# A change to a kernel

A Trainium2 kernel in raw Bass for eight cores. Each change is traced through the code before it is run; then its result is given, and at the end why.

## The inputs

The reference program's inputs, by name, type and shape, before any split over the cores:

~~~text
x: float32 [2, 1024, 256]
cond_1024: float32 [2, 256]
L0_cond_wi: float32 [256, 256]
L0_cond_ni: float32 [256]
L0_cond_wf: float32 [256, 256]
L0_cond_nf: float32 [256]
L0_cond_wg: float32 [256, 256]
L0_cond_ng: float32 [256]
L0_cond_wo: float32 [256, 256]
L0_cond_no_: float32 [256]
L0_cond_gn: float32 [256]
L0_cond_wm1: float32 [2048, 256]
L0_cond_nm1: float32 [256]
L0_cond_wm2: float32 [256, 1024]
L0_cond_nm2: float32 [1024]
L0_cond_wa0: float32 [256, 256]
L0_cond_na0: float32 [256]
L0_cond_wa1: float32 [1792, 256]
L0_cond_na1: float32 [256]
L0_cond_wa2: float32 [256, 896]
L0_cond_na2: float32 [896]
L0_cond_wa3: float32 [1536, 256]
L0_cond_ba3: float32 [1536]
L0_cond_na3: float32 [256]
L0_cond_wr: float32 [1536]
L0_cond_wa4: float32 [1536, 1536]
L0_cond_ba4: float32 [1536]
L0_cond_na4: float32 [1536]
L1_cond_Wqkv: float32 [256, 768]
L1_cond_bqkv: float32 [768]
L1_cond_Wproj: float32 [256, 256]
L1_cond_bproj: float32 [256]
L1_cond_W1: float32 [256, 1024]
L1_cond_b1: float32 [1024]
L1_cond_W2: float32 [1024, 256]
L1_cond_b2: float32 [256]
L1_cond_Wt: float32 [256, 1536]
L1_cond_bt: float32 [1536]
L1_cond_g1: float32 [256]
L1_cond_be1: float32 [256]
L1_cond_g2: float32 [256]
L1_cond_be2: float32 [256]
L2_cond_g1: float32 [256]
L2_cond_w_ada1: float32 [512, 256]
L2_cond_b_ada1: float32 [512]
L2_cond_w_qkv: float32 [768, 256]
L2_cond_b_qkv: float32 [768]
L2_cond_w_proj: float32 [256, 256]
L2_cond_b_proj: float32 [256]
L2_cond_g2: float32 [256]
L2_cond_w_ada2: float32 [512, 256]
L2_cond_b_ada2: float32 [512]
L2_cond_w_fc1: float32 [1024, 256]
L2_cond_b_fc1: float32 [1024]
L2_cond_w_fc2: float32 [256, 1024]
L2_cond_b_fc2: float32 [256]
L3_cond_norm1_w: float32 [256]
L3_cond_film1_w: float32 [256, 512]
L3_cond_film1_b: float32 [512]
L3_cond_q_w: float32 [256, 256]
L3_cond_q_b: float32 [256]
L3_cond_k_w: float32 [256, 256]
L3_cond_k_b: float32 [256]
L3_cond_v_w: float32 [256, 256]
L3_cond_v_b: float32 [256]
L3_cond_proj_w: float32 [256, 256]
L3_cond_proj_b: float32 [256]
L3_cond_norm2_w: float32 [256]
L3_cond_film2_w: float32 [256, 512]
L3_cond_film2_b: float32 [512]
L3_cond_mlp_w1: float32 [256, 1024]
L3_cond_mlp_b1: float32 [1024]
L3_cond_mlp_w2: float32 [1024, 256]
L3_cond_mlp_b2: float32 [256]
~~~

## The kernel

This version passes the check below. Parts that the changes do not touch are left out, as marked.

~~~python
from contextlib import ExitStack
import numpy as np
import concourse.bass as bass
from concourse import mybir
F32 = mybir.dt.float32
BF16 = mybir.dt.bfloat16
ACT = mybir.ActivationFunctionType
ALU = mybir.AluOpType
AX = mybir.AxisListType
NCORES, BATCHES = 8, 2
GROUP = NCORES // BATCHES
P = 128
B, L, D = 1, 1024, 256
# ... lines 14 to 17 left out
TB = L // P
# ... lines 19 to 23 left out
H, HD = 16, 16
HG = 4
NG = B * H // HG
OUT6 = 6 * D
ADA_H = 64 * ((int(D * 4.0 * 2 / 3) + 255) // 64)
BANK = 512
MAGIC = 1.5 * 2.0 ** 23
def ranges(items):
    at, out = 0, {}
# ... lines 33 to 64 left out
STACKS = 3
# ... lines 66 to 76 left out
        self.sem, self.base = sem, 0
    def upto(self, n):
        return self.sem, self.base + n
# ... lines 80 to 87 left out
    def close(self, **reached):
        for n, k in reached.items():
            self._all[n].base += k
class Chain:
    def __init__(self, count):
        self.sem, self.n = count.sem, 0
    def mark(self, ins):
        ins.then_inc(self.sem, 1)
        self.n += 1
    def settle(self, eng):
        eng.wait_ge(self.sem, self.n)
# ... lines 99 to 112 left out
        self.whole, self.at = whole, 0
# ... lines 114 to 131 left out
def condition(nc, m, S, io):
# ... lines 133 to 154 left out
    KO = OUT6 // P
    col, ada_cols, cst = a.f32(KO), a.f32(3, KO), a.f32(32)
# ... lines 157 to 165 left out
    above, below = spare[0], spare[1]
# ... lines 167 to 175 left out
        at, n = VECS[name]
        return io["vecs"][at:at + n].partition_broadcast(B)
    def part(name):
        at, n = ADA[name]
# ... lines 180 to 208 left out
    with nc.Block() as block:
# ... lines 210 to 271 left out
        def _(act):
# ... lines 273 to 280 left out
            def big_sum(at, arrived, j, cols):
                act.wait_ge(*arrived.upto(16))
                act.wait_ge(*absum.upto(len(SMALL) + at))
                nc.scalar.activation(junk_big[:, 0:cols.stop - cols.start], big[j][:, cols], ACT.Abs,
                                     accum_out=absums[:, 8 + at:9 + at]).then_inc(absum.sem, 1)
# ... lines 286 to 425 left out
        def _(dve):
            mark, settle, link = dve_chain.mark, lambda: dve_chain.settle(dve), lambda i: dve_chain.link(dve, i)
# ... lines 428 to 593 left out
    S.close(rows_in=16, w_absum=len(W0_GATES), w_sums_mm=1, w_shifted=len(W0_GATES))
class RestWeights:
# ... lines 596 to 605 left out
        at, n = W0_RAW[name], W0[name][1]
        return self.m.arena[:, at:at + n]
    def magnitudes(self, act):
        for n, (i, at) in enumerate(self.parts):
# ... lines 610 to 616 left out
        for n, (i, at) in enumerate(self.parts):
# ... lines 618 to 621 left out
        ch, mean = self.m.dve_chain, self.m.wmean
# ... lines 623 to 633 left out
        self.nc.scalar.activation(w, w, ACT.Copy, scale=self.scale[:, i:i + 1], bias=MAGIC).then_inc(self.shifted.sem, 1)
    def signs(self, act, name):
        at, n = W0[name]
        act.wait_ge(*self.shifted.upto(W0_REST.index(name) + 1))
        self.nc.scalar.activation(self.m.w[:, at:at + n], self.raw(name), ACT.Sign, bias=self.m.unshift[:, :]).then_inc(self.ternary.sem, 1)
    def close(self, S):
        S.close(w_absum=len(self.parts), w_sums_mm=1, w_scales=1, w_shifted=len(W0_REST))
class LaterParams:
    PARTS = [("Wt", 0), ("Wt", 1), ("Wt", 2), ("film1", 0), ("film2", 0), ("ada1", 0), ("ada2", 0)]
    def __init__(self, nc, m, S, io, a):
# ... lines 644 to 647 left out
        two = lambda ap: ap.rearrange("b (i d) -> b i d", i=2)
        at = B * PMAX * D
# ... lines 650 to 657 left out
        at, n = COND[name]
# ... lines 659 to 672 left out
        at, n = COND[f"ada{i + 1}"]
# ... lines 674 to 684 left out
        ch = self.m.dve_chain
# ... lines 686 to 729 left out
    def read_row(self, act, j, bank):
# ... lines 731 to 733 left out
        for h, (to, plus) in enumerate(self.targets(j)):
            ins = self.nc.scalar.activation(to, self.m.ps[0:B, bank + h * D:bank + (h + 1) * D], ACT.Copy, scale=scale, bias=plus)
        ins.then_inc(self.read.sem, 1)
    def v(self, name, n=1):
        at, size = VECS[name]
# ... lines 739 to 742 left out
        mark, link = self.m.pool_chain.mark, lambda ins: self.m.pool_chain.link(pool, ins)
# ... lines 744 to 760 left out
    def done(self, pool):
        self.m.pool_chain.settle(pool)
        pool.memset(self.small[0:B, 15:16], 0.0).then_inc(self.step.sem, 1)
    def close(self, S):
        S.close(params_out=16)
# ... lines 766 to 769 left out
    at, n = PARAMS[f"L{layer}"]
# ... lines 771 to 781 left out
    at = PARAMS[f"L{layer}"][0]
# ... lines 783 to 786 left out
    for name, done in zip(WL, raw_in):
        at, n = WL[name]
        sp.dma_start(raw[:, at:at + n], io[f"w{layer}"][:, at:at + n]).then_inc(done.sem, 16)
def hgrn_gates(nc, m, S, g, io):
# ... lines 791 to 801 left out
    ch = m.dve_chain
    BESIDE = 3
    REST_SUMS = 5 * BANK
    FILLS = [("rows", n) for n in range(6)] + [("row", j) for j in range(BESIDE)] + [("sums", 0)]
# ... lines 806 to 809 left out
    def wait_free(eng, x):
        n = slot_of[x] - 2
        if n >= 0:
            what, j = FILLS[n]
# ... lines 814 to 818 left out
    with nc.Block() as block:
# ... lines 820 to 823 left out
        def _(dve):
            mark, settle, link = ch.mark, lambda: ch.settle(dve), lambda i: ch.link(dve, i)
# ... lines 826 to 902 left out
        def _(pe):
            def turn(c):
# ... lines 905 to 977 left out
    S.close(var_ready=CH, rstd_ready=CH, quant_ready=3 * CH, turned=6 * CH, ints_ready=6 * CH, gates_mm=T,
            gates_read=3 * T, film_ready=CH, weighted=2 * CH)
    rest.close(S)
    return later
def hgrn_scan(nc, m, S, g, later):
    chan_mm, chan_ready, scanned, back_mm, normed, var_ready, rstd_ready = S(
# ... lines 984 to 987 left out
    a.at = 3 * T * D
# ... lines 989 to 993 left out
    a.at = RAW_AT
# ... lines 995 to 998 left out
    ch = m.dve_chain
# ... lines 1000 to 1002 left out
    gn, no = m.srow[:, 3 * D:4 * D], m.srow[:, 4 * D:5 * D]
    with nc.Block() as block:
# ... lines 1005 to 1008 left out
        def _(dve):
            mark, settle, link = ch.mark, lambda: ch.settle(dve), lambda i: ch.link(dve, i)
# ... lines 1011 to 1143 left out
    S.close(chan_mm=4 * CH, chan_ready=4 * CH, scanned=KD * CH, back_mm=CH, normed=CH, var_ready=2 * CH,
            rstd_ready=2 * CH, quant_ready=CH, turned=2 * CH, ints_ready=2 * CH, out_mm=T, out_ready=T - CT, added=CH - 1)
# ... lines 1146 to 1152 left out
        bank = (6 + k) * BANK
# ... lines 1154 to 1168 left out
        at = 2 * BANK + t * D
# ... lines 1170 to 1178 left out
        at = 2 * BANK + t * D
# ... lines 1180 to 1184 left out
    at = VECS[{2: "L2_b_proj", 3: "L3_proj_b"}[layer]][0] - VECS[LAYER_ROWS[layer][0]][0]
# ... lines 1186 to 1198 left out
def residual(pool, m, att, out_ready, added, c, gate):
# ... lines 1200 to 1202 left out
    for t in range(CT):
        ins = pool.tensor_tensor(att[:, p, t, :], att[:, p, t, :], m.param(c * CT // TB, gate), ALU.mult)
        m.pool_chain.mark(ins)
    m.pool_chain.settle(pool)
    for t in range(CT):
        ins = pool.tensor_tensor(x[:, t, :], x[:, t, :], att[:, p, t, :], ALU.add)
# ... lines 1209 to 1215 left out
def ternary_mlp(nc, m, S, io, layer):
# ... lines 1217 to 1224 left out
        at, n = table[name]
# ... lines 1226 to 1232 left out
        at = VECS["L2_vb"][0]
# ... lines 1234 to 1247 left out
    ch = m.dve_chain
# ... lines 1249 to 1270 left out
    with nc.Block() as block:
# ... lines 1272 to 1275 left out
        def _(dve):
            mark, settle, link = ch.mark, lambda: ch.settle(dve), lambda i: ch.link(dve, i)
# ... lines 1278 to 1475 left out
        def _(pe):
            def turn_bank(n, src, done):
# ... lines 1478 to 1482 left out
                mm.then_inc(done.sem, 1)
# ... lines 1484 to 1530 left out
        def _(act):
            load_table(nc, m, act, ACT.Copy)
            def read_bank(dst, n, done, upto):
                act.wait_ge(*done.upto(upto))
                bank = (4 + n % 2) * BANK
                nc.scalar.activation(dst, m.ps[:, bank:bank + BANK], ACT.Copy, bias=-MAGIC).then_inc(ints_ready.sem, 1)
# ... lines 1537 to 1541 left out
            def row_sums(c):
# ... lines 1543 to 1545 left out
                for t in range(CT):
                    nc.scalar.activation(row_squares[:, t, :], u[:, c % 2, t, :], ACT.Square,
                                         accum_out=ss[:, c % 2, t:t + 1]).then_inc(row_ss.sem, 1)
# ... lines 1549 to 1567 left out
            def sum_squares(i):
# ... lines 1569 to 1574 left out
                nc.scalar.activation(squares[:, p, :], hid[:, p, :], ACT.Square, accum_out=hss[:, i % HIDDEN, :]).then_inc(hid_var.sem, 1)
            def read_out(i):
# ... lines 1577 to 1580 left out
                nc.scalar.activation(att[:, i % 4, :], m.ps[:, at:at + D], ACT.Copy, scale=hdq[:, i % SCALES, :]).then_inc(out_ready.sem, 1)
# ... lines 1582 to 1585 left out
            def high_weights():
                act.wait_ge(*raw_in.upto(16))
                nc.scalar.activation(qkv_high, qkv_raw, ACT.Copy).then_inc(w_high.sem, 1)
# ... lines 1589 to 1615 left out
    S.close(w_high=1, next_in_qkv=16, hid_scale=T, film_ready=CH - 1, row_ss=CT * n_norm, weighted=CH - 1, rstd2_ready=n_norm, var_ready=CH - 1, rstd_ready=CH - 1, quant_ready=CH - 1, turned=2 * CH,
            ints_ready=2 * CH + 2 * T, up_mm=n_up * T,
            gate_ready=T, hid_ready=T if gated else 0, hid_var=T if gated else 0, hid_rstd=T if gated else 0,
            hid_normed=T if gated else 0, hid_quant=T, hid_turned=2 * T, out_mm=T, out_ready=T, added=pool_rows, pre_ready=0 if gated else T,
            biased=0 if gated else CH)
# ... lines 1621 to 1627 left out
    S.close(stored=16)
def dense_rows(nc, m, dve, ch, c, p, hf, bn, mv, ve, rstd, var_ready, rstd_there, eps, scale, shift, centred, x=None):
# ... lines 1630 to 1632 left out
def row_statistics(nc, dve, ch, x, p, bn, mv, ve, var_ready, eps, centred):
    mark, settle, link = ch.mark, lambda: ch.settle(dve), lambda i: ch.link(dve, i)
# ... lines 1635 to 1668 left out
class FirstRows:
    def __init__(self, m, S, layer, mlp):
        a = Arena(m.arena)
        a.at = AHEAD_AT
        self.rows, self.dq = a.f32(1, CT, D), a.f32(2, CT)
# ... lines 1674 to 1725 left out
    def squares(self, nc, act, junk):
        act.wait_ge(*self.ready.upto(1))
        for t in range(CT):
            nc.scalar.activation(junk[:, t, :], self.rows[:, 0, t, :], ACT.Square,
                                 accum_out=self.ss[:, 0, t:t + 1]).then_inc(self.squares_ready.sem, 1)
    def quantize_weighted(self, nc, m, dve):
        ch = m.dve_chain
# ... lines 1733 to 1755 left out
    def close(self, S):
        S.close(**{f"{self.kind}_{n}": 1 for n in ("var", "rstd", "ready")})
        if self.layer == 0:
            S.close(**{f"{self.kind}_{n}": 1 for n in ("weighted", "rstd2", "quant")}, **{f"{self.kind}_squares": CT})
def high_part(nc, m, act, high, c, k, turned, high_ready, n=CW):
    act.wait_ge(*turned.upto(2 * c + k + 1))
    nc.scalar.activation(high[:, c % 2, k, 0:n], m.ps[:, (6 + k) * BANK:(6 + k) * BANK + n], ACT.Copy).then_inc(high_ready.sem, 1)
# ... lines 1763 to 1772 left out
def later_weights(pool, m, layer):
    raw = raw_weights(m)
    for name in LATER:
        at, n = WL[name]
        src, high, low = raw[:, at:at + n], m.w[:, at:at + n], m.w[:, WL_COLS + at:WL_COLS + at + n]
        if layer == 2:
            m.pool_chain.link(pool, pool.tensor_scalar(src, src, 1.0, -1.0, ALU.min, ALU.max))
            ins = pool.tensor_scalar(high, src, MAGIC, MAGIC, ALU.add, ALU.subtract)
        else:
            ins = pool.tensor_tensor(low, src, high, ALU.subtract)
        m.pool_chain.link(pool, ins)
def attention_rows(nc, m, S, io, layer):
# ... lines 1785 to 1793 left out
    a.at = T * D
    qf = a.f32(4, CW)
    a.at = 2 * T * D + STACK_WORDS
# ... lines 1797 to 1806 left out
    ch = m.dve_chain
    rows_in, = S("rows_in")
    stacks = Stacks(m, S, io)
    at, n = WL["qkv"]
# ... lines 1811 to 1814 left out
    with nc.Block() as block:
        @block.sync
        def _(sp):
# ... lines 1818 to 1820 left out
            def write_pair(c, pair):
                for half, (src, done) in enumerate(zip(halves, (qk_high, qk_low))):
                    sp.wait_ge(*done.upto(4 * c + 2 * (pair + 1)))
# ... lines 1824 to 1836 left out
        def _(dve):
            mark, settle, link = ch.mark, lambda: ch.settle(dve), lambda i: ch.link(dve, i)
# ... lines 1839 to 1881 left out
            def v_outputs(c):
# ... lines 1883 to 1885 left out
                for t in range(CT):
                    dve.wait_ge(*v_mm.upto(2 * c + t // 2 + 1))
                    psv = m.ps[:, 4 * BANK + t * D:4 * BANK + (t + 1) * D]
                    if dense:
                        ins = nc.vector.tensor_tensor(m.v[:, c * CT + t, :], psv, vb, ALU.add)
                    else:
                        ins = nc.vector.scalar_tensor_tensor(m.v[:, c * CT + t, :], psv, dq[:, p, t:t + 1], vb, ALU.mult, ALU.add)
                    ins.then_inc(v_ready.sem, 1)
# ... lines 1894 to 1915 left out
        def _(act):
# ... lines 1917 to 1928 left out
            def scale_rows(c):
# ... lines 1930 to 1932 left out
                nc.scalar.activation(dq_row[:, c % 2, :], m.ps[:, 6 * BANK:7 * BANK], ACT.Copy).then_inc(dq_ready.sem, 1)
# ... lines 1934 to 1953 left out
        def _(pe):
            def turn(c):
# ... lines 1956 to 2004 left out
    S.close(var_ready=CH - 1, rstd_ready=CH - 1, film_ready=CH - 1, turned=2 * CH, high_ready=2 * CH, low_ready=2 * CH if dense else 0, qk_mm=4 * CH,
# ... lines 2006 to 2008 left out
SHIFT = 3 * HD
HALF_ROWS = P // 2
LOADS = 12
# ... lines 2012 to 2014 left out
HALF = L // 2
NH = 2 * NG
TQ = HALF // P
UNITS = HG * TQ * 2
STEP_UNITS = UNITS // TB
STEP_ORDER = (("keys", 0), "tile", ("keys", 1), ("values", 0), "tile", "tile", ("values", 1), "tile")
OUT_STEP = 2
# ... lines 2022 to 2027 stand in the diff
FIRST_FILLS = ("pair",) * 2 + ("unit",) + ("unit", "unit", "pair") * (FIRST_PAIRS - 2) + ("unit",) * 3
def place(h):
    i = h // 2
    return i // (H // HG), i % (H // HG), h % 2
class Stacks:
    def __init__(self, m, S, io):
        a = Arena(m.arena)
        a.at = 2 * T * D
        self.q, self.k = a.bf16(STACKS, HG // 2, L), a.bf16(STACKS, HG // 2, L)
        self.key_words = m.arena[:, 2 * T * D + STACK_WORDS // 2:2 * T * D + STACK_WORDS]
        self.arrived = S(*(f"stack_in{i}" for i in range(STACKS)))
        self.preset, self.first_in = S("preset", "first_in")
        self.io = io
    def load(self, sp, i):
        b, hg, _ = place(2 * i)
        cols = slice(b * L, (b + 1) * L)
# ... lines 2044 to 2052 left out
        rows = self.io["qk"][half, blk + hg // 2, 64 * (hg % 2):64 * (hg % 2) + 64, cols]
        return rows.rearrange("(j two p) n -> two p j n", two=2, p=HD)[odd]
    def _queries(self, sp, s, hg, to, cols, arrived):
        for odd in range(2):
            for r, half in enumerate((0, 0, 1)):
                at = HALF_ROWS * odd + r * HD
                sp.dma_start(self.q[at:at + HD, s, :, to], self._rows(half, 0, hg, odd, cols)).then_inc(arrived.sem, 16)
    def _keys(self, sp, s, hg, to, cols, arrived):
        for odd in range(2):
            for r, half in enumerate((0, 1, 0)):
                at = HALF_ROWS * odd + r * HD
                sp.dma_start(self.k[at:at + HD, s, :, to], self._rows(half, 2, hg, odd, cols)).then_inc(arrived.sem, 16)
    def clear(self, pool):
        for odd in range(2):
            pool.memset(self.key_words[HALF_ROWS * odd + 32:HALF_ROWS * (odd + 1), :], TWO_ONES).then_inc(self.preset.sem, 1)
def attention(nc, m, S, io, layer):
    s_mm, maxed, neg_ready, max_turned, max_read = S("s_mm", "maxed", "neg_ready", "max_turned", "max_read")
    row_in = S(*(f"row_in{i}" for i in range(2)))
    st_mm, exped, pv_mm, ot_ready, o_turned, normed, v_copied, ones_set = S(
# ... lines 2072 to 2078 stand in the diff
    stack_in, q_st, k_st = stacks.arrived, stacks.q, stacks.k
    a = Arena(m.arena)
    v = a.f32(T, D)
    o_rows = a.f32(T, D)
    a.at += STACK_WORDS
    v_st = a.f32(2, TB, HG, 32)
    prob = a.f32(SLOTS, HG, HALF)
    o_t = a.f32(2, HALF)
    maxes, neg = a.f32(2, UNITS // 2, 2), a.f32(2, UNITS // 2)
    max_t, first_max_t = a.bf16(2, P), a.bf16(HALF)
    rec = a.f32(2, TQ, HG)
    above = a.f32(FIRST_PAIRS, 2, HALF)
    minus_k = a.bf16(HG // 2, HALF)
    assert a.at <= RAW_AT + WL["proj"][0]
    m.o = o_rows
    scale = HD ** -0.5
    ch = m.dve_chain
    steps = NH * TB
    units = FIRST_UNITS + (NH - 1) * UNITS
    def first_col(pair, odd):
        return (2 * (pair // TQ) + odd) * TQ + pair % TQ
    def unit_at(u):
        if u < FIRST_UNITS:
            return 0, first_col(*divmod(u, 2)), 1
# ... lines 2103 to 2108 stand in the diff
    done, last_turn = 0, steps
    for step in fills:
        upto = min(FIRST_UNITS + STEP_UNITS * (step + 1) + AHEAD_UNITS, units)
        if step == last_turn:
            fills[step].append(("turn", NH - 1))
        for u in range(done, upto):
            fills[step].append(("unit", u))
            h, n = divmod(u - FIRST_UNITS, UNITS)
            if u >= FIRST_UNITS and n + 1 == (TURN_BEHIND if h else 2):
                fills[step].append(("turn", h))
            if u == units - 1:
                last_turn = step + 1
        done = max(done, upto)
        if step % TB == OUT_STEP and step > TB:
            fills[step].append(("out", step // TB - 1))
    assert done == units
# ... lines 2125 to 2127 left out
    ring = [x for step in range(-1, steps) for x in fills_of(step)] + [("out", NH - 1)]
    slot_of = {x: n for n, x in enumerate(ring)}
    def rows_of(h):
        return 16 * (HG * (h // 2) + 2 if h % 2 == 0 else HG * (h // 2 + 1))
    def loaded(s, n):
        return 16 * (LOADS * n - (0 if s else LOADS // 2))
    def shift_row(j):
# ... lines 2135 to 2140 stand in the diff
        eng.dma_start(q_st[shift_row(odd), 0, :, 0:HALF], first_max_t[odd:HG:2, :]).then_inc(row_in[0].sem, 16)
    with nc.Block() as block:
        @block.sync
        def _(sp):
            def load_maxima(h):
                s, q = h // 2 % STACKS, h % 2
                sp.wait_ge(*max_read.upto(h + 1))
                if h == 0:
                    first_shifts(sp, 0)
                for j in range(HG if h else 0):
                    sp.dma_start(q_st[shift_row(j), s, j // 2, q * HALF:(q + 1) * HALF],
                                 max_t[j * TQ:(j + 1) * TQ, q, :]).then_inc(row_in[q].sem, 16)
            stacks.load_first_queries(sp, 1)
            stacks.load(sp, 1)
            for h in range(NH):
                load_maxima(h)
                i = h // 2 + 2
                if h % 2 == 0 and i < NG:
                    if h == 0:
                        sp.wait_ge(*qk_out1.upto(0))
                    if i >= STACKS:
                        sp.wait_ge(*st_mm.upto(4 * TB * (i - STACKS + 1)))
                    stacks.load(sp, i)
        @block.gpsimd
        def _(pool):
            pool.wait_ge(*negated.upto(1))
            pool.memset(v_st, 0.0).then_inc(ones_set.sem, 1)
            pool.wait_ge(*ones_set.upto(1))
            pool.memset(v_st[:, :, :, :, HD:HD + 1], 1.0).then_inc(ones_set.sem, 1)
            pool.wait_ge(*ones_set.upto(2))
            for i in range(NG):
                if i == 2:
                    add_output_bias(pool, m, layer)
                if i == 3:
                    if layer == 1:
                        pool.wait_ge(*w_high.upto(len(high_pieces)))
                    later_weights(pool, m, layer)
                b, hg, _ = place(2 * i)
                if i >= 2:
                    pool.wait_ge(*pv_mm.upto(2 * TB * (i - 1)))
                for t in range(TB):
                    ins = pool.tensor_copy(v_st[:, i % 2, t, :, 0:HD],
                                           v[:, b * TB + t, hg * HG * HD:(hg + 1) * HG * HD].rearrange("p (j d) -> p j d", j=HG))
                    if t < TB - 1:
                        m.pool_chain.mark(ins)
                ins.then_inc(v_copied.sem, 1)
        @block.tensor
        def _(pe):
            def fill(x):
# ... lines 2190 to 2196 stand in the diff
                if x[0] == "turn":
                    pe.wait_ge(*neg_ready.upto(x[1] + 1))
                    if x[1] == 0:
                        for t in range(TQ):
                            mm = nc.tensor.transpose(m.ps[0:HG, bank + t * P:bank + (t + 1) * P], neg[:, 0, t::TQ], m.ident[:, :])
                        mm.then_inc(max_turned.sem, 1)
                        return
                    nc.tensor.transpose(m.ps[0:HG * TQ, bank:bank + P], neg[:, x[1] % 2, :], m.ident[:, :]).then_inc(max_turned.sem, 1)
                    return
                h, col, half = unit_at(x[1])
                i = h // 2
                if h == 1 and x[1] == last_of(0):
                    pe.wait_ge(*stack_in[0].upto(16 * LOADS // 2))
                if h and h % 2 == 0 and x[1] == last_of(h - 1):
                    pe.wait_ge(*stack_in[i % STACKS].upto(loaded(i % STACKS, i // STACKS + 1)))
                row_scores(h, col, half, bank).then_inc(s_mm.sem, 1)
            def row_scores(h, col, half, bank):
                s, j, q = h // 2 % STACKS, col // TQ, TQ * (h % 2) + col % TQ
                rows = slice(HALF_ROWS * (j % 2), HALF_ROWS * (j % 2) + SHIFT)
                return nc.tensor.matmul(m.ps[:, bank:bank + BANK], q_st[rows, s, j // 2, q * P:(q + 1) * P],
                                        k_st[rows, s, j // 2, half * BANK:(half + 1) * BANK], start=True, stop=True)
            def spread(pair):
                if pair >= 2:
                    pe.wait_ge(*pair_read.upto(pair - 1))
                for n in range(2):
                    if n and pair == 0:
                        pe.wait_ge(*negated.upto(1))
                    for odd in range(2):
                        bank, col = (2 + 2 * (pair % 2) + odd) * BANK, first_col(pair, odd)
                        j, t = divmod(col, TQ)
                        rows = slice(HALF_ROWS * odd, HALF_ROWS * odd + SHIFT)
                        keys = minus_k[rows, j // 2, :] if n else k_st[rows, 0, j // 2, 0:HALF]
                        mm = nc.tensor.matmul(m.ps[:, bank:bank + BANK], q_st[rows, 0, j // 2, t * P:(t + 1) * P], keys,
                                              start=(n == 0), stop=(n == 1))
                mm.then_inc(pair_mm.sem, 1)
            def key_scores(step, r):
                h, t = step // TB, step % TB
                s, q = h // 2 % STACKS, h % 2
# ... lines 2235 to 2243 left out
                mm.then_inc(st_mm.sem, 1)
            def values(step, r):
                h, t = step // TB, step % TB
                if r == 0:
                    if t == 0:
                        if h % 2 == 0:
                            pe.wait_ge(*v_copied.upto(h // 2 + 1))
# ... lines 2251 to 2268 left out
            def warm_halves(*widths):
                pe.wait_ge(*pair_read.upto(FIRST_PAIRS - 1))
# ... lines 2271 to 2274 left out
            pe.wait_ge(*stacks.first_in.upto(16 * 3 * LOADS // 2))
# ... lines 2276 to 2292 left out
            pe.wait_ge(*pair_read.upto(FIRST_PAIRS))
            for step in range(steps):
                tiles = fills_of(step)
                for what in STEP_ORDER:
# ... lines 2297 to 2301 left out
                    elif step:
                        values(step - 1, what[1])
# ... lines 2304 to 2308 left out
            for r in range(2):
                values(steps - 1, r)
            keep_warm(nc, m, 2, WARM_END)
            fill(("out", NH - 1))
        @block.vector
        def _(dve):
            def tile_max(x):
                if x[0] != "unit":
                    return
# ... lines 2318 to 2324 stand in the diff
                    nc.vector.tensor_tensor_reduce(more, m.ps[:, bank:bank + BANK], more, 1.0, LOWEST, ALU.add, ALU.max,
                                                   accum_out=maxes[:, 0, col, 0:1]).then_inc(maxed.sem, 1)
                    return
                nc.vector.tensor_reduce(maxes[:, h % 2, col, half:half + 1], m.ps[:, bank:bank + BANK], AX.X, ALU.max).then_inc(maxed.sem, 1)
                if u == units - 1:
                    negate(h)
# ... lines 2331 to 2337 stand in the diff
            def normalize(h):
                b, hg, q = place(h)
                dve.wait_ge(*o_turned.upto(h + 1))
                bank = ring_bank(("out", h))
                src = m.ps[:, bank:bank + BANK].rearrange("p (t j d) -> p t j d", t=TQ, j=HG)
                ch.link(dve, nc.vector.reciprocal(rec[:, q, :, :], src[:, :, :, HD]))
                tile = b * TB + q * TQ
                dst = o_rows[:, tile:tile + TQ, hg * HG * HD:(hg + 1) * HG * HD].rearrange("p t (j d) -> p t j d", j=HG)
                nc.vector.tensor_tensor(dst, src[:, :, :, 0:HD], rec[:, q, :, :].unsqueeze(3).to_broadcast([P, TQ, HG, HD]),
                                        ALU.mult).then_inc(normed.sem, 1)
            dve.wait_ge(*stacks.first_in.upto(16 * 3 * LOADS // 2))
            whole = HALF_ROWS + SHIFT
            nc.vector.tensor_scalar(minus_k[0:whole, :, :], k_st[0:whole, 0, :, HALF:L], -1.0, None, ALU.mult).then_inc(negated.sem, 1)
# ... lines 2351 to 2356 stand in the diff
                    normalize(step // TB - 1)
                for x in fills_of(step):
                    tile_max(x)
                if AHEAD and layer == 2 and step == steps - TB + OUT_STEP + 2:
                    dve.wait_ge(*normed.upto(NH // B))
                    dve.wait_ge(*v_copied.upto(NG // B))
                    for c in range(AHEAD):
                        ch.mark(quantize_outputs(nc, m, dve, c))
            normalize(NH - 1)
        @block.scalar
        def _(act):
            def exps(step):
                for r in range(2):
                    act.wait_ge(*st_mm.upto(2 * step + r + 1))
# ... lines 2371 to 2374 left out
            def read_outputs(h):
# ... lines 2376 to 2378 left out
                nc.scalar.activation(o_t[:, h % 2, :], m.ps[:, PV_BANK:PV_BANK + HALF], ACT.Copy).then_inc(ot_ready.sem, 1)
            def read_maxima(h):
                act.wait_ge(*max_turned.upto(h + 1))
                if h >= 2:
                    act.wait_ge(*row_in[h % 2].upto(rows_of(h - 2)))
                bank = ring_bank(("turn", h))
                if h == 0:
                    nc.scalar.activation(first_max_t[0:HG, :], m.ps[0:HG, bank:bank + HALF], ACT.Copy).then_inc(max_read.sem, 1)
                    act.wait_ge(*max_read.upto(1))
# ... lines 2388 to 2393 stand in the diff
                nc.scalar.activation(m.w[:, at:at + n], raw_weights(m)[:, at:at + n], ACT.Copy).then_inc(w_high.sem, 1)
            load_table(nc, m, act, ACT.Exp)
            for pair in range(FIRST_PAIRS):
                act.wait_ge(*pair_mm.upto(pair + 1))
                bank = (2 + 2 * (pair % 2)) * BANK
                nc.scalar.activation(above[:, pair, :, :].rearrange("p j n -> p (j n)"), m.ps[:, bank:bank + L], ACT.Relu).then_inc(pair_read.sem, 1)
            act.wait_ge(*qk_out1.upto(0))
# ... lines 2401 to 2418 stand in the diff
            first_in=16 * 3 * LOADS // 2, **{f"stack_in{s}": loaded(s, n) for s, n in enumerate(loads)})
def quantize_outputs(nc, m, dve, c):
    mark, link = m.dve_chain.mark, lambda i: m.dve_chain.link(dve, i)
    o, u = m.o[:, c * CT:(c + 1) * CT, :], m.v[:, c * CT:(c + 1) * CT, :]
    am, scale, dq = (m.out_scales[:, i, c, :] for i in range(3))
    link(nc.vector.tensor_reduce(am, o, AX.X, ALU.max, apply_absolute_value=True))
# ... lines 2425 to 2432 left out
def projection(nc, m, S, layer):
# ... lines 2434 to 2436 left out
    at, n = WL["proj"]
    w = [m.w[:, h * WL_COLS + at:h * WL_COLS + at + n].rearrange("p (k n) -> p k n", k=KD) for h in range(2 if dense else 1)]
    a = Arena(m.arena)
    a.at = 2 * T * D
    high, low, product = a.bf16(2, KD, CW), a.bf16(2, KD, CW), a.f32(T, D)
    ch = m.dve_chain
# ... lines 2443 to 2445 left out
    with nc.Block() as block:
# ... lines 2447 to 2495 left out
        def _(act):
# ... lines 2497 to 2505 left out
            for t in range(0 if dense else CT, 0 if dense else T):
                act.wait_ge(*out_mm.upto(t // 2 * 2 + 2))
                at = out_bank(t // CT, t % CT)
                done = nc.scalar.activation(product[:, t, :], m.ps[:, at:at + D], ACT.Copy,
                                            scale=m.out_scales[:, 2, t // CT, t % CT:t % CT + 1])
                if t % 2:
                    done.then_inc(scaled_out.sem, 1)
        @block.tensor
        def _(pe):
            def turn(c):
# ... lines 2516 to 2544 left out
    S.close(turned=2 * CH, high_ready=2 * CH, low_ready=2 * CH if dense else 0, quant_ready=0 if dense else CH - AHEAD, out_mm=T, scaled_out=(T if dense else T - CT) // 2)
def dense_mlp(nc, m, S, io, layer):
# ... lines 2547 to 2556 left out
    ch = m.dve_chain
    first, following = FirstRows(m, S, layer, True), FirstRows(m, S, layer + 1, False) if layer == 1 else None
    def halves(name, k):
        at, n = WL[name]
# ... lines 2561 to 2565 left out
        eps, rows, gate, bias = 1e-5, (4, 5), 6, lambda b: m.param(b, 7)
    else:
        at = VECS["L3_mlp_b2"][0] - VECS[LAYER_ROWS[3][0]][0]
        eps, rows, gate, bias = 1e-6, (2, 3), None, lambda b: m.srow[:, at:at + D]
# ... lines 2570 to 2577 left out
    with nc.Block() as block:
# ... lines 2579 to 2673 left out
        def _(pe):
            def turn(c):
# ... lines 2676 to 2708 left out
        def _(act):
# ... lines 2710 to 2723 left out
            def weight_sums(which):
                for i in which:
# ... lines 2726 to 2728 left out
                    nc.scalar.activation(junk[:, 0:raw_parts[i].shape[1]], raw_parts[i], ACT.Abs,
                                         accum_out=absums[:, i:i + 1]).then_inc(w_absum.sem, 1)
            def weight_scaling(which):
                act.wait_ge(*w_scales.upto(1))
                for i in which:
                    nc.scalar.activation(raw_parts[i], raw_parts[i], ACT.Copy, scale=wscale[:, i:i + 1]).then_inc(w_scaled.sem, 1)
# ... lines 2735 to 2744 left out
    S.close(var_ready=CH - 1, rstd_ready=CH - 1, film_ready=CH - 1, turned=2 * CH, high_ready=2 * CH, low_ready=2 * CH, up_mm=KH * CH,
            gelu_ready=KH * CH, hid_high=KH * CH, hid_low=KH * CH, out_mm=T, out_ready=T - CT, gated=CT, biased=CH)
    if prepares:
        S.close(w_absum=n_w, w_sums_mm=1, w_scales=1, w_shifted=n_w, **{f"next_in_{n}": 16 for n in WL})
def wide_rows(nc, m, S, io):
# ... lines 2750 to 2759 left out
    a.at = WIDE_AT + OT * D
# ... lines 2761 to 2765 left out
    ch = m.dve_chain
    raw, raw_in = raw_weights(m), dict(zip(WL, S(*(f"next_in_{n}" for n in WL))))
    def part(name, h=0):
        at, n = WL[name]
        return m.w[:, h * WL_COLS + at:h * WL_COLS + at + n]
    def raw_part(name):
        at, n = WL[name]
# ... lines 2773 to 2783 left out
    with nc.Block() as block:
# ... lines 2785 to 2788 left out
        def _(dve):
            def take_own():
                for r in range(GROUP):
                    x, flag = m.X[:, r * OT:(r + 1) * OT, :], m.own_flags[:, r:r + 1]
                    if r == 0:
                        ins = nc.vector.tensor_scalar(m.own, x, flag, None, ALU.mult)
                    else:
                        ins = nc.vector.scalar_tensor_tensor(m.own, x, flag, m.own, ALU.mult, ALU.add)
# ... lines 2797 to 2852 left out
        def _(act):
            load_table(nc, m, act, ACT.Copy)
            def weight_high(name):
                act.wait_ge(*raw_in[name].upto(16))
                nc.scalar.activation(part(name), raw_part(name), ACT.Copy).then_inc(w_high.sem, 1)
# ... lines 2858 to 2875 left out
        def _(pe):
            def turn(c):
# ... lines 2878 to 2909 left out
    S.close(var_ready=CH, rstd_ready=CH, film_ready=CH, turned=KD * n, high_ready=KD * n, low_ready=KD * n, qk_mm=KD * n,
            qk_high=KD * n, qk_low=KD * n, v_mm=2 * CH, v_ready=CT // 2 * CH, v_halved=CH - 1, rows_in=ROW_LOADS, film_in=16 * B, w_high=len(LATER),
            **{f"next_in_{n}": 16 for n in LATER})
def wide_attention(nc, m, S, layer):
    scores_mm, neg_ready, exped, p_turned, p_high, p_low, pv_mm, normed = S(
# ... lines 2915 to 2917 left out
    a.at = WIDE_AT
# ... lines 2919 to 2925 left out
    ch = m.dve_chain
    PAIRS = ((0, 0), (0, 1), (1, 0))
    with nc.Block() as block:
# ... lines 2929 to 2937 left out
        def _(pe):
# ... lines 2939 to 2947 left out
            def turn(g):
# ... lines 2949 to 2955 left out
            def values(g):
# ... lines 2957 to 2959 left out
                if g >= 2:
                    pe.wait_ge(*normed.upto(g - 1))
# ... lines 2962 to 2974 left out
        def _(dve):
            def row_max(g):
# ... lines 2977 to 2981 left out
                nc.vector.tensor_scalar(neg[:, g % 2, :], neg[:, g % 2, :], scale, None, ALU.mult).then_inc(neg_ready.sem, 1)
# ... lines 2983 to 2986 left out
            def normalize(g):
# ... lines 2988 to 2990 left out
                nc.vector.tensor_scalar(m.o[:, g, :], m.ps[:, at:at + D], rec[:, g % 2, :], None, ALU.mult).then_inc(normed.sem, 1)
# ... lines 2992 to 3000 left out
        def _(act):
            load_table(nc, m, act, ACT.Exp)
            def exp(g):
                act.wait_ge(*neg_ready.upto(g + 1))
                if g >= 2:
                    act.wait_ge(*p_turned.upto(g - 1))
                if g >= 4:
                    act.wait_ge(*normed.upto(g - 3))
# ... lines 3009 to 3021 left out
    S.close(scores_mm=OT, neg_ready=OT, exped=OT, p_turned=OT, p_high=OT, p_low=OT, pv_mm=OT, normed=OT, v_halved=2)
def own_projection(nc, m, S):
    turned, high_ready, low_ready, out_mm = S("turned", "high_ready", "low_ready", "out_mm")
    at, n = WL["proj"]
    w = [m.w[:, h * WL_COLS + at:h * WL_COLS + at + n].rearrange("p (k n) -> p k n", k=KD) for h in range(2)]
    a = Arena(m.arena)
    a.at = WIDE_AT + OT * D
    high, low = a.bf16(2, KD, CW), a.bf16(2, KD, CW)
    ch = m.dve_chain
# ... lines 3031 to 3059 left out
    S.close(turned=KD, high_ready=KD, low_ready=KD, out_mm=1)
# ... lines 3061 to 3068 left out
    ch = m.dve_chain
    def halves(name, k):
        at, n = WL[name]
# ... lines 3072 to 3075 left out
    at = VECS["L3_mlp_b2"][0] - VECS[LAYER_ROWS[3][0]][0]
# ... lines 3077 to 3079 left out
        bank = j % UP_BANKS * BANK
# ... lines 3081 to 3136 left out
    S.close(turned=KD, high_ready=KD, low_ready=KD, up_mm=KH, gelu_ready=KH, hid_high=KH, hid_low=KH, out_mm=OT, biased=1)
# ... lines 3138 to 3165 left out
        m.ps = ctx.enter_context(nc.psum_tensor("ps", [P, 8 * BANK], F32))
        m.param = lambda b, i: m.prow[:, (b * PMAX + i) * D:(b * PMAX + i + 1) * D]
        S = Counts(nc, ctx)
# ... lines 3169 to 3241 left out
~~~

## The check

Each version is built for the chip and then run in the instruction-level simulator with its race detector on. The run must end, and the outputs must be finite and agree with the reference within bounds. A version can fail by a data race, a semaphore race, a deadlock, NaN or inf, wrong values, a read of memory that it has not written, or a refusal by the build. The simulator fills memory that was never written with NaN and refuses most reads of bytes that still belong to an earlier tile.

## Change 1, to the kernel above

~~~diff
--- before.py
+++ after.py
@@ -2022,6 +2022,7 @@
 FIRST_UNITS = HG * TQ
 FIRST_PAIRS = FIRST_UNITS // 2
 LOWEST = -3.0e38
+COPIED = (1, 6)
 WARM_ROWS, WARM_FIRST, WARM_TURN, WARM_END = {1: 32, 2: 50}, {1: 15, 2: 18}, 3, 10
 AHEAD_UNITS = 14
 TURN_BEHIND = 4
@@ -2072,7 +2073,7 @@
         "st_mm", "exped", "pv_mm", "ot_ready", "o_turned", "normed", "v_copied", "ones_set")
     w_high, = S("w_high")
     pair_mm, pair_read, qk_out1 = S("pair_mm", "pair_read", "qk_out1")
-    negated, = S("negated")
+    negated, copied = S("negated", "copied")
     high_pieces = [(name, WL[name][0] + at, BANK) for name in LATER for at in range(0, WL[name][1], BANK)] if layer == 1 else []
     later_in = dict(zip(LATER, S(*(f"next_in_{n}" for n in LATER))))
     stacks = Stacks(m, S, io)
@@ -2103,6 +2104,11 @@
         h, n = divmod(u - FIRST_UNITS, UNITS)
         two, half, odd = n // 4, n // 2 % 2, n % 2
         return h + 1, (2 * (two // TQ) + odd) * TQ + two % TQ, half
+    copied_units = [FIRST_UNITS + h * UNITS + 4 * two + 1 for h in range(NH - 1) for two in COPIED]
+    copy_of = {u: n for n, u in enumerate(copied_units)}
+    fold_of = {u + 2: n for n, u in enumerate(copied_units)}
+    def copy_at(n):
+        return above[:, n % FIRST_PAIRS, 0, :]
     def last_of(h):
         return FIRST_UNITS + h * UNITS
     fills = {step: [] for step in range(-1, steps)}
@@ -2135,6 +2141,8 @@
         return slice(HALF_ROWS * (j % 2) + SHIFT, HALF_ROWS * (j % 2) + SHIFT + 1)
     RING = (0, 1, 7)
     PV_BANK = 6 * BANK
+    def seen(u):
+        return u + 1 - len([c for c in copied_units if c <= u])
     def ring_bank(x):
         return RING[slot_of[x] % len(RING)] * BANK
     def first_shifts(eng, odd):
@@ -2190,7 +2198,10 @@
                 n, bank = slot_of[x], ring_bank(x)
                 if n >= len(RING):
                     what, j = ring[n - len(RING)]
-                    pe.wait_ge(*{"unit": maxed, "turn": max_read, "out": normed}[what].upto(j + 1))
+                    if what == "unit" and j in copy_of:
+                        pe.wait_ge(*copied.upto(copy_of[j] + 1))
+                    else:
+                        pe.wait_ge(*{"unit": maxed, "turn": max_read, "out": normed}[what].upto(seen(j) if what == "unit" else j + 1))
                 if x[0] == "out":
                     turn_outputs(x[1], bank)
                     return
@@ -2318,7 +2329,15 @@
                 u = x[1]
                 h, col, half = unit_at(u)
                 bank = ring_bank(x)
+                if u in copy_of:
+                    return
                 dve.wait_ge(*s_mm.upto(u + 1))
+                if u in fold_of:
+                    dve.wait_ge(*copied.upto(fold_of[u] + 1))
+                    first_half = copy_at(fold_of[u])
+                    nc.vector.tensor_tensor_reduce(first_half, m.ps[:, bank:bank + BANK], first_half, 1.0, LOWEST, ALU.max, ALU.max,
+                                                   accum_out=maxes[:, h % 2, col, 1:2]).then_inc(maxed.sem, 1)
+                    return
                 if h == 0:
                     dve.wait_ge(*pair_read.upto(u // 2 + 1))
                     more = above[:, u // 2, u % 2, :]
@@ -2331,7 +2350,7 @@
                 elif h >= 2 and u == last_of(h - 1):
                     negate(h - 1)
             def negate(h):
-                dve.wait_ge(*maxed.upto(last_of(h)))
+                dve.wait_ge(*maxed.upto(seen(last_of(h) - 1)))
                 if h >= 2:
                     dve.wait_ge(*max_turned.upto(h - 1))
                 nc.vector.tensor_reduce(neg[:, h % 2, :], maxes[:, h % 2, :, :] if h else maxes[:, 0, :, 0:1], AX.X, ALU.max, negate=True).then_inc(neg_ready.sem, 1)
@@ -2351,6 +2370,10 @@
             for n, x in enumerate(early):
                 if n == FIRST_UNITS:
                     negate(0)
+                    dve.wait_ge(*neg_ready.upto(1))
+                    for two in COPIED:
+                        ch.mark(nc.vector.memset(maxes[:, :, (2 * (two // TQ) + 1) * TQ + two % TQ, 0:1], LOWEST))
+                    ch.settle(dve)
                 tile_max(x)
             for step in range(steps):
                 if step % TB == OUT_STEP + 1 and step > TB:
@@ -2388,6 +2411,11 @@
                     first_shifts(act, 1)
                     return
                 nc.scalar.activation(max_t[0:HG * TQ, h % 2, :], m.ps[0:HG * TQ, bank:bank + P], ACT.Copy).then_inc(max_read.sem, 1)
+            def copy_scores(u):
+                n, bank = copy_of[u], ring_bank(("unit", u))
+                act.wait_ge(*s_mm.upto(u + 1))
+                act.wait_ge(*maxed.upto(seen(copied_units[n - FIRST_PAIRS] + 2) if n >= FIRST_PAIRS else FIRST_UNITS))
+                nc.scalar.activation(copy_at(n), m.ps[:, bank:bank + BANK], ACT.Copy).then_inc(copied.sem, 1)
             def high_piece(i):
                 name, at, n = high_pieces[i]
                 act.wait_ge(*later_in[name].upto(16))
@@ -2401,18 +2429,22 @@
             for x in early:
                 if x[0] == "turn":
                     read_maxima(x[1])
+                elif x[1] in copy_of:
+                    copy_scores(x[1])
             for step in range(steps):
                 exps(step)
                 for x in fills_of(step):
                     if x[0] == "turn":
                         read_maxima(x[1])
+                    elif x[0] == "unit" and x[1] in copy_of:
+                        copy_scores(x[1])
                 if step % TB == 0 and step:
                     read_outputs(step // TB - 1)
                 if 0 <= step - TB < len(high_pieces):
                     high_piece(step - TB)
             read_outputs(NH - 1)
     loads = [len([i for i in range(NG) if i % STACKS == s]) for s in range(STACKS)]
-    S.close(s_mm=units, maxed=units, pair_mm=FIRST_PAIRS, pair_read=FIRST_PAIRS, negated=1, neg_ready=NH, max_turned=NH, max_read=NH, st_mm=2 * steps,
+    S.close(s_mm=units, maxed=units - len(copied_units), copied=len(copied_units), pair_mm=FIRST_PAIRS, pair_read=FIRST_PAIRS, negated=1, neg_ready=NH, max_turned=NH, max_read=NH, st_mm=2 * steps,
             exped=2 * steps, pv_mm=steps, ot_ready=NH, o_turned=NH, normed=NH, v_copied=NG, preset=2, ones_set=2,
             row_in0=rows_of(NH - 2), row_in1=rows_of(NH - 1), w_high=len(high_pieces),
             **{f"next_in_{n}": 16 for n in LATER if layer == 1},
~~~

### Trace

**Step 1, the hunks.**
- `COPIED = (1, 6)`: a new constant.
- New semaphore `copied`.
- `copied_units`, `copy_of`, `fold_of`, `copy_at`: some score units are stored into `above[:, n % FIRST_PAIRS, 0, :]`.
- `seen(u)`: renumbers `maxed`.
- PE `fill`: the ring-bank release waits on `copied` or on renumbered `maxed`.
- DVE `tile_max`: skips a copied unit and folds it two units later into `maxes[..., 1:2]`.
- `negate`: renumbered wait.
- DVE early loop: memsets of `maxes[..., 0:1]` to LOWEST.
- ACT: `copy_scores`, called in the early loop and in steps.
- `S.close`: new totals.

**Step 2, indices.** The printed constants give TB=8, HG=4, NG=4, NH=8, TQ=4, UNITS=32, STEP_UNITS=4, FIRST_UNITS=16, FIRST_PAIRS=8, units=240. Copied units are 16+32h+5 and 16+32h+25 for h=0..6: 21, 41, 53, 73, ..., 213, 233, fourteen in all. Unit 21 has n=5: two=1, half=0, odd=1, col=5. Its fold, unit 23, has n=7: two=1, half=1, odd=1, col=5. For two=6, n=25 and n=27 give col 14, halves 0 and 1. The pairs match. The memset column `(2 * (two // TQ) + 1) * TQ + two % TQ` is 5 and 14, the same columns.

**Step 3, does the renumbered `maxed` match the increments?** DVE increments it in unit order, one per non-copied unit. Unit 20 brings it to 21, 21 adds nothing, 22 brings it to 22; seen(22)=23-1=22. Fold 23 gives 23 and seen(23)=23. Total is 240-14=226, which is the close value. `negate` uses seen(last_of(h)-1): h=0 gives seen(15)=16; h=1 gives seen(47)=48-2=46, the count once unit 47 is done. Could a skipped unit swallow a `negate` call? Those calls hang on n=0 and on unit 239 (n=31); copied and folded n are 5, 7, 25, 27. None coincides.

**Step 4, the ring banks.** Is a bank rewritten while ACT still reads it? The early order has units 0..17, turn 0 after unit 17, then 18..29, so unit 21 has slot 22 and unit 24 has slot 25, the same bank. PE at unit 24 executes `pe.wait_ge(*copied.upto(copy_of[j] + 1))`, that is copied ≥ 1, raised on the completed ACT copy. ACT in turn waits `s_mm.upto(u + 1)` before reading. For any other unit, maxed at seen(j) includes that unit's own reduction. No bank has ACT and DVE on it together, since a copied unit is read only by ACT. The Trainium skill's PSUM page makes reads against reads a collision too, but here PE refills a ring bank only behind the wait for its last reader, and the next reader waits for that fill.

**Step 5, the buffer `above`.** Copy n=0..7 overwrites `above[:, n, 0, :]`, last used by first unit 2n, which DVE updates in place. ACT waits maxed ≥ 16, so all sixteen first units have completed. That also orders ACT's copy behind its own earlier Relu write, by way of DVE's use. Copy 8 (unit 149) reuses row 0 and waits seen(21+2)=23, the completion of fold 23. Copy 13 reuses row 5 and waits for fold 5. DVE reads after `copied.upto(fold_of[u] + 1)`, in copy order on one FIFO engine.

Does another writer touch these bytes later in the phase? `assert a.at <= RAW_AT + WL["proj"][0]` keeps the tensors below the proj weights; the printed sync queue writes only `q_st` shift rows and stacks. The body of `add_output_bias` is left out; only its call is printed, and that names nothing of this arena range.

**Step 6, `maxes`.** Column 5, index 0 is never written by a copied unit. Both parities get LOWEST after `dve.wait_ge(*neg_ready.upto(1))`, so negate(0)'s read of index 0 has finished, as have the first units' accumulator writes. `ch.settle(dve)` closes the memsets before unit 16. No later unit writes these two cells: for every head from 1 on, that column's half 0 is the copied one. negate(1) therefore reads LOWEST and the folded maximum, with no unwritten byte. Is the early index 16 really unit 16? Turn 0 follows unit 17, so indices 0..15 are the first units; the line defining `early` is left out, though the retained `negate(0)` at that index fits.

**Step 7, arithmetic and operands.** The fold takes in0 from PSUM and in1 from SBUF, hence one PSUM tensor and no two-SBUF quadrant hazard. It applies max elementwise, then max with LOWEST as the start; scale 1.0 does nothing. The result is max over both 512-key halves, written to index 1; its output overwrites in1 at identical addresses. The passing form differs only in `ALU.add`. The ACT copy is fp32 to fp32, 512 columns, one bank, scores unaltered.

**Step 8, deadlock in the early section.** ACT handles turn 0 first, then `copy_scores(21)`. Turn 0 needs neg_ready 1, which DVE gives after unit 15; ACT's copy needs s_mm 22 and maxed 16. PE reaches unit 21 with older banks freed by units DVE has read and by ACT's read of turn 0. DVE stops at fold 23 until copied 1, PE at 24 until the same. No cycle.

**Step 9, deadlock in steps.** Step s takes units 30+4s..33+4s. Unit 41 is the last of step 2, 53 of step 5, 73 of step 10: always the step's last unit. ACT copies it after `exps(step)`, which needs both `st_mm` of that step; `STEP_ORDER` issues keys 0 and keys 1 before the second tile. Unit 75 in step 11 is the fold of 73; PE needs the bank of 73 for it, since ("out", 0) takes one slot after 73. That needs only exps(10) and the copy, whose keys are already queued.

Step 5 holds 50, 51, turn 1, 52, 53; ACT reads turn 1 before copying 53, in the ring's order. At step 11, DVE runs normalize(0) first; it needs the out turn of step 10, fed by ACT's read at step 8. PE's out fill there waits for unit 71, which DVE has in step 10. Could copy reuse block? Copy 8 waits for a fold about 126 units back. The inner lines of `exps` are left out; its dependencies on earlier values work do not point forward in anything printed.

**Step 10, close and names.** `copied=14` equals ACT's calls: one in early, thirteen in steps up to unit 233 at step 50. `copied` has one incrementing engine. `elif x[1] in copy_of` in the early loop follows the turn test, and the step loop tests for "unit", so an out index cannot match.

**Step 11, weighing.** No fault was found. The riskiest access is ACT's overwrite of `above`, closed by `act.wait_ge(*maxed.upto(...))`; the bank's release is closed by the `copied` wait in `fill`. The left-out parts of `exps` and `early` carry the remaining doubt. The forecast is a pass.

Verdict before the run: it passes the check (chance of passing: 89 in 100).

### Result

The version was refused by the build.

~~~text
AssertionError: tensor_tensor_reduce: (op0=max, op1=max) has no custom-DVE op; supported combos are [('add', 'add'), ('add', 'max'), ('add', 'min'), ('mult', 'add'), ('mult', 'max'), ('subtract', 'max')]
  line 3208, in <lambda>: lambda: attention(nc, m, S, io, 1),
  line 2324, in attention: @block.vector
  line 2377, in _: tile_max(x)
  line 2338, in tile_max: nc.vector.tensor_tensor_reduce(first_half, m.ps[:, bank:bank + BANK], first_half, 1.0, LOWEST, ALU.max, ALU.max,
~~~

## Trying a fix

The build refuses `tensor_tensor_reduce` with `op0=max, op1=max`: its list pairs `max` as the reduction only with `add`, `mult` or `subtract`. The traceback reaches it through `tile_max(x)` at line 2377 and the call at line 2338, inside the `attention` call for layer 1. The change's branch `if u in fold_of:` makes that call for unit 23, the first fold, so nothing ran. The older call is legal because it is `ALU.add, ALU.max`; Step 7 treated the operation as interchangeable.

A repair has to give the maximum over the stored half and the PSUM half. Adding the halves would be wrong. An elementwise `tensor_tensor` maximum followed by `tensor_reduce` does it and leaves the ScalarE copy and its counts alone. The second instruction reads what the first wrote, so the chain must link them, and only the second may raise `maxed`. No other printed call has this pair.

~~~diff
--- before.py
+++ after.py
@@ -2336,6 +2336,6 @@
                     dve.wait_ge(*copied.upto(fold_of[u] + 1))
                     first_half = copy_at(fold_of[u])
-                    nc.vector.tensor_tensor_reduce(first_half, m.ps[:, bank:bank + BANK], first_half, 1.0, LOWEST, ALU.max, ALU.max,
-                                                   accum_out=maxes[:, h % 2, col, 1:2]).then_inc(maxed.sem, 1)
+                    ch.link(dve, nc.vector.tensor_tensor(first_half, m.ps[:, bank:bank + BANK], first_half, ALU.max))
+                    nc.vector.tensor_reduce(maxes[:, h % 2, col, 1:2], first_half, AX.X, ALU.max).then_inc(maxed.sem, 1)
                     return
                 if h == 0:
~~~

Both instructions use forms the kernel already has, apart from `ALU.max` in `tensor_tensor`. The link completes the PSUM read and the SBUF write before the reduction, so `maxed` still releases both the ring bank and the row of `above`. Each fold raises `maxed` once, keeping the total at 226, and the chain gains fourteen marks of its own. The main risk is a race or wait cycle that the build refusal hid; the traced order speaks against one. Chance of passing: 87 in 100.

The patched version passed the check.

The pass confirms that `tensor_tensor` with `ALU.max` followed by the linked `tensor_reduce` builds and, with the waits and counts of the change, meets the check; the patched version was not run on a chip. The patch cures the fault for the check. It gives up the single-instruction fold: VectorE now issues two instructions with a wait between them, while the ScalarE copy stays. No other printed call needs mending.

## Why change 1 failed

`tensor_tensor_reduce` is built from a fixed set of custom operations, so its two operators are accepted or refused as a pair; an operator legal in other calls need not be legal here. The rule comes from the builder's assertion, and semaphores and memory play no part. Before the change the one printed call kept to the accepted `ALU.add, ALU.max`.

On a chip. The build refuses this version, so no program exists and nothing reaches a chip.

The trace in hindsight. Step 7 went wrong. It took up the right call, checked where its operands live and what it computes, and then passed over the operators with "The passing form differs only in `ALU.add`". Any pair of operators was taken to be accepted, without a rule to support it. Step 11 then placed the remaining doubt in the left-out parts of `exps` and `early`, so its forecast of a pass fell with step 7.

The printed code shows `tensor_tensor_reduce` before the change only with `ALU.add, ALU.max`. It also shows a longer route to the same kind of maximum: `spread` multiplies by `minus_k` to form a difference, ACT applies `ACT.Relu`, and DVE adds the other half. That route was a reason to ask whether a fused max was available, but no proof that it was not. The exact list appears only in the message.

The build stopped before any ordering could be tested in the failing version. The patched version keeps the change's waits, ring slots, `seen` values and totals, adds only the chain link inside each fold, and its pass agrees with the conclusions of steps 2 to 6 and 8 to 10.

To carry over. When a change gives `tensor_tensor_reduce` a new pair of operators, check that exact pair against the combinations the builder supports. Legal operands and a correct formula do not show that the pair exists.
